# A change to a kernel

A Trainium2 kernel in raw Bass. Each change is traced through the code before it is run; then its result is given, and at the end why.

## The inputs

From the reference program:

~~~python
kernel_name = 'mk_xattn_ffn_d2_seqx_r2_54a787'
~~~

The reference program's inputs, by name, type and shape:

~~~text
x: float32 [2, 2048, 512]
ctx_1024: float32 [2, 128, 512]
itok_BxS_0_511: int32 [2, 2048]
L0_xattn_Wq: float32 [512, 512]
L0_xattn_Wkv: float32 [1024, 512]
L0_xattn_Wo: float32 [512, 512]
L0_ffn_rhs: float32 [512, 512]
L1_xattn_in_proj_weight: float32 [1536, 512]
L1_xattn_in_proj_bias: float32 [1536]
L1_xattn_out_w: float32 [512, 512]
L1_xattn_out_b: float32 [512]
L1_ffn_w_switch: float32 [512, 8]
L1_ffn_b_switch: float32 [8]
L1_ffn_w1: float32 [8, 512, 2048]
L1_ffn_b1: float32 [8, 2048]
L1_ffn_w2: float32 [8, 2048, 512]
L1_ffn_b2: float32 [8, 512]
~~~

## The kernel

This version passes the check below. Parts that the changes do not touch are left out, as marked.

~~~python
import numpy as np
import concourse.bass as bass
from concourse import mybir
from contextlib import ExitStack
P = 128
B, S, D = 2, 2048, 512
T = B * S
KEYS = 128
H, HD = 16, 32
KC = D // P
HPC = H // KC
SUP = 512
NSUB = SUP // P
# ... lines 14 to 16 left out
E, F = 8, 2048
CAP = T // 2 // E
RT = CAP // P
# ... lines 20 to 28 left out
UNITS = KC * NSUB
ROWS_BUF = 4
LAG = 3
XT_AT = (3, 4, 5, 6)
Q_AT = (8, 10, 13, UNITS)
PV_AT = tuple(NSUB * (m + 1) + LAG for m in range(KC - 1)) + (UNITS,)
TAIL_FROM, TAIL_STEP = (10, 9), (2, 1)
def tail_at(layer, j):
    return TAIL_FROM[layer] + TAIL_STEP[layer] * j
def build(nc, x, ctxT, segT, seg, wq0, wkv0, wo0, rhs, wqkv1, bq1, bk1, bv1, wo1, bo1,
# ... lines 39 to 49 left out
    with ctx:
# ... lines 51 to 68 left out
        w_stage = sb("w_stage", [P, KC, D], fp32)
# ... lines 70 to 91 left out
        xs = sb("xs", [P, NSUB, ROW], fp32)
# ... lines 93 to 164 left out
        ld_w = {n: sem("ld_" + n) for n in
# ... lines 166 to 170 left out
        wq_hi_done, wq_done, wo_hi_done, wo_done = (sem("wq_hi_done"), sem("wq_done"),
                                                    sem("wo_hi_done"), sem("wo_done"))
# ... lines 173 to 187 left out
        o_done, res_done = sem("o_done"), sem("res_done")
# ... lines 189 to 194 left out
        x2_store = [sem(f"x2_store{j}") for j in range(NSUB)]
# ... lines 196 to 211 left out
        def bodies(engine, L, emit, loads=False):
# ... lines 213 to 227 left out
        def at(i, value):
            return isinstance(i, int) and i == value
        def layers(L, i):
            return (1 if at(i, NSUP - 1) else L), (0 if at(i, 0) else L)
        X2_FIRST = 16 * E * RT // NSUB
# ... lines 233 to 248 left out
        def _(sp):
            def load(dst, src, s):
                sp.dma_start(dst, src).then_inc(s, 16)
            def chunked(w):
                return w.rearrange("(k p) n -> p k n", p=P)
            load(ctxT_sb, chunked(ctxT), ld_w["ctx"])
            load(wk_stage[0], chunked(wkv0[:, 0:D]), ld_w["wk0"])
            for dst, src in SMALL:
                load(dst, src, ld_w["small"])
            load(wv_stage[0], chunked(wkv0[:, D:2 * D]), ld_w["wv0"])
            for j in range(NSUB):
                load(xa[:, j, :], x_tiles[j, :, :], xa_load[j])
            load(w_stage[:, :, :], chunked(wq0), ld_w["wq0"])
            load(wk_stage[1], chunked(wqkv1[:, D:2 * D]), ld_w["wk1"])
            load(wv_stage[1], chunked(wqkv1[:, 2 * D:3 * D]), ld_w["wv1"])
            load(bv_sb, bv1.to_broadcast([P, D]), ld_w["bv"])
            w1_u = w1.rearrange("e (k p) (u f) -> e u p k f", p=P, u=NU)
            w2_u = w2.rearrange("e (u c p) d -> e u p c d", p=P, u=NU)
            def rows_load(e):
                wait(sp, e_T, RT * e)
                for r in range(RT):
                    load(tokn[:, r, :], slot_tiles[RT * e + r, :, 0:D], tokn_load)
            def result_loads(e):
                wait(sp, e_yout, RT * e)
                for r in range(RT):
                    load(tok[:, r, :], slot_tiles[RT * e + r, :, :], tok_load)
                load(b2_sb[:, :], b2[bass.ds(e, 1), :].to_broadcast([P, D]), b2_load)
            def w1_load(e, u):
                load(w1_raw[:, u, :, :], w1_u[e, u, :, :, :], w_load[0][u])
            def w2_load(e, u):
                load(w2_raw[:, u, :, :], w2_u[e, u, :, :, :], w_load[1][u])
            def unit_loads(e, u):
                wait(sp, e_h, UC * (NU * (e - 1) + u + 1))
                w1_load(e, u)
                wait(sp, w_lo_done, NU * (e - 1) + u + 1)
                w2_load(e, u)
            def expert(e, more, units=True):
                for u in range(NU):
                    if units:
                        unit_loads(e, u)
                if more:
                    rows_load(e + 1)
                result_loads(e)
            def load_xa(L, i, j):
                wait(sp, xT_done, NSUB * (NSUP * L + i - 1) + j + 1)
                if L == 1:
                    sp.wait_ge(x2_store[j], X2_FIRST + 16 * (i + 1))
                load(xa[:, j, :], (x_tiles, x2_tiles)[L][NSUB * i + j, :, :], xa_load[j])
            def load_xb(L, i, j):
                wait(sp, res_done, NSUB * (NSUP * L + i - 1) + j + 1)
                load(xb[:, j, :], (x_tiles, x2_tiles)[L][NSUB * i + j, :, :], xb_load[j])
            def body(L, i, front, middle, tail, batch):
                FL, TL = layers(L, i)
                if L == 1 and at(i, 0):
                    sp.wait_ge(wq_done, 2)
                    load(w_stage[:, :, :], chunked(wo1), ld_w["wo1"])
                if front and FL == 0:
                    wait(sp, hide_step, 2 * i + 1)
# ... lines 307 to 312 stand in the diff
                        load_xb(L, i, j)
                if L == 1 and at(i, NSUP - 1):
                    sp.wait_ge(q_done, KC * 2 * NSUP)
                    for u in range(NU // 2):
                        w1_load(0, u)
                        w2_load(0, u)
                    for u in range(NU // 2, NU):
                        w1_load(0, u)
                if L == 1 and at(i, NSUP):
                    sp.wait_ge(rows_done, UNITS * 2 * NSUP)
                    for u in range(NU // 2, NU):
                        w2_load(0, u)
                for j in range(NSUB):
                    if not isinstance(i, int) or i < NSUP - 2:
                        load_xa(L, i + 2, j)
                    elif L == 0:
                        load_xa(1, i + 2 - NSUP, j)
                if at(i, -1):
                    sp.wait_ge(wq_done, 1)
                    load(w_stage[:, :, :], chunked(wo0), ld_w["wo0"])
                if L == 0 and at(i, 0):
# ... lines 334 to 341 stand in the diff
                    for j in range(NSUB):
                        if TL == 0:
                            n = NSUB * (NSUP * L + i - 1) + j
                            sp.wait_ge(x2_done, n + 1)
                            load(x2_tiles[n, :, :], xs[:, j, 0:D], x2_store[j])
                        else:
                            n = NSUB * (i - 1) + j
                            sp.wait_ge(r_plain, n + 1)
                            load(out_tiles[n, :, :], xn[:, j, :], plain_store)
                if tail and TL == 1:
                    sp.wait_ge(slot_store, 16 * NSUB * i)
                    sp.sem_inc(xs_free, 1)
                if L == 1 and at(i, 0):
                    for j in range(NSUB):
                        sp.wait_ge(x2_store[j], X2_FIRST + 16 * NSUP)
                    sp.sem_inc(xs_free, 1)
                    sp.wait_ge(f_deq, NT)
                    load(bo_sb[:, :], bo1.to_broadcast([P, D]), ld_w["bo"])
            bodies(sp, 0, body, loads=True)
            bodies(sp, 1, body, loads=True)
            sp.wait_ge(slot_store, 16 * NT)
            sp.wait_ge(plain_store, PLAIN_ALL)
            rows_load(0)
            expert(0, True, units=False)
            with sp.Fori(1, E - 1) as e:
                expert(e, True)
            expert(E - 1, False)
        @block.gpsimd
        def _(pool):
            g = nc.gpsimd
            steps = [0]
            def step(ins):
                steps[0] += 1
                ins.then_inc(pool_step, 1)
                pool.wait_ge(pool_step, steps[0])
            step(g.memset(ident[:, :], 0.0))
            g.affine_select(out=ident[:, :], in_=ident[:, :], compare_op=ALU.not_equal, fill=1.0,
                            base=0, pattern=[[-1, P]], channel_multiplier=1).then_inc(consts_ready, 1)
            g.memset(kd_hi[:, :, :, :].bitcast(fp32), 0.0).then_inc(consts_ready, 1)
            g.memset(eps_half[:, :], -0.5)
            g.memset(minus_magic[:, :], -MAGIC)
            g.memset(carry[:, :], 0.0)
            g.memset(onesb[:, :], 1.0)
            step(g.memset(upto[:, :], 1.0))
            g.affine_select(out=upto[:, :], in_=upto[:, :], compare_op=ALU.is_ge, fill=0.0,
                            base=0, pattern=[[1, P]], channel_multiplier=-1)
            g.iota(key_num[:, :], pattern=[[0, 1]], base=0, channel_multiplier=1,
                   allow_small_or_imprecise_dtypes=True)
            g.iota(lane8[:, :], pattern=[[1, E]], base=0, channel_multiplier=0,
                   allow_small_or_imprecise_dtypes=True)
            g.iota(token_num[:, :], pattern=[[P, NT]], base=0, channel_multiplier=1).then_inc(consts_ready, 1)
            g.memset(xs[:, 1:NSUB, D:ROW], 0.0)
            def inverse_root(ve, mv, r, ready, count, mid, mid_count, done):
                wait_apart(pool, ready, count)
                g.tensor_scalar(ve[:, :], mv[:, :, 1], EPS, 0.0, ALU.add, ALU.add).then_inc(mid, 1)
                pool.wait_ge(mid, mid_count)
                n = ve.shape[1]
                g.tensor_tensor(r[:, :], ve[:, :], eps_half[:, 0:n], ALU.pow).then_inc(done, 1)
            def empty_slot():
                pool.wait_ge(v_done, 2 * B)
                step(g.memset(xs[:, 0, :], 0.0))
                g.iota(xs[:, 0, D:D + 1].bitcast(i32), pattern=[[0, 1]], base=NOWHERE,
                       channel_multiplier=0).then_inc(empty_row, 2)
            def body(L, i, front, middle, tail, batch):
                n, nf, nb = NSUP * L + i, NSUP * L + i + 1, NSUP * L + i - 1
                FL, TL = layers(L, i)
                if L == 0 and at(i, 0):
                    empty_slot()
                def bias_xb(j):
                    pool.wait_ge(xb_load[j], 16 * (nb + 1))
                    g.tensor_tensor(xb[:, j, :], xb[:, j, :], bo_sb[:, :], ALU.add).then_inc(xb_biased, 1)
                def normalise(u):
                    pool.wait_ge(inv_done, UNITS * n + u + 1)
                    pu = prow[:, u % ROWS_BUF, :].rearrange("p (g k) -> p g k", g=HPC)
                    g.tensor_tensor(pu, pu, inv[:, u % ROWS_BUF, :].unsqueeze(2).to_broadcast([P, HPC, KEYS]),
                                    ALU.mult).then_inc(norm_done, 1)
                for u in range(UNITS + 1):
                    if tail and TL == 1 and u < NSUB:
# ... lines 420 to 426 stand in the diff
                    if front and u == 1:
                        inverse_root(var_eps, mean_var, rstd, aggr, NSUB * (nf + 1), rstd_step, nf + 1, rstd_done)
                    if tail and u == 6:
                        inverse_root(t_var_eps, t_mean_var, t_rstd, t_aggr, NSUB * (nb + 1), t_rstd_step, nb + 1,
                                     t_rstd_done)
                    for j in range(NSUB):
                        if tail and TL == 0 and u == min(tail_at(0, j) + 2, UNITS):
                            pool.wait_ge(f_deq, NSUB * nb + j + 1)
                            g.tensor_tensor(xs[:, j, 0:D], xs[:, j, 0:D], xn[:, j, :], ALU.add).then_inc(x2_done, 1)
                if tail and TL == 1:
                    wait_apart(pool, r_slot, i)
                    for j in range(NSUB):
                        pool.indirect_dma_start(
                            slots_dram, bass.IndirectOffsetOnAxis(ap=slot[:, j:j + 1], axis=0),
                            xs[:, j, :], None, bounds_check=E * CAP - 1, oob_is_err=False).then_inc(slot_store, 16)
                if L == 1 and at(i, 0):
                    pool.wait_ge(ld_w["bo"], 16)
                    for j in range(NSUB):
                        pool.wait_ge(x2_store[j], X2_FIRST)
            bodies(pool, 0, body)
            bodies(pool, 1, body)
            def roots(e):
                inverse_root(e_var_eps, e_mean_var, e_rstd, e_aggr, RT * (e + 1), e_rstd_step, e + 1, e_rstd_done)
            def scatter(e):
                for r in range(RT):
                    wait_apart(pool, e_yout, RT * e + r + 1)
                    pool.indirect_dma_start(
                        out, bass.IndirectOffsetOnAxis(ap=tok_id[:, r:r + 1], axis=0),
                        y_sb[:, r, :], None, bounds_check=T - 1, oob_is_err=False).then_inc(y_store, 16)
            roots(0)
            pool.wait_ge(plain_store, PLAIN_ALL)
            with pool.Fori(0, E - 1) as e:
                roots(e + 1)
                scatter(e)
            scatter(E - 1)
            pool.wait_ge(y_store, 16 * E * RT)
        @block.scalar
        def _(act):
            a = nc.scalar
            def k_copy(L):
                for m in range(KC):
                    act.wait_ge(k_done, KC * L + m + 1)
                    bank = g_bank[m % 2][:, 0:B * KEYS]
                    if L == 0:
                        a.activation(kT[L][:, m // 2, m % 2, :], bank, ACT.Copy).then_inc(k_evac, 1)
                    else:
                        a.activation(kT[L][:, m // 2, m % 2, :], bank, ACT.Identity, bias=bk_sb[:, m:m + 1]).then_inc(k_evac, 1)
            def k_high(L, b):
                act.wait_ge(k_evac, KC * (L + 1))
                if L == 0:
                    act.wait_ge(consts_ready, 2)
                else:
                    act.wait_ge(rows_done, UNITS * NSUP_B * (b + 1))
                for g in range(HPC):
                    rows = slice(HD * g, HD * (g + 1))
                    a.activation(kd_hi[rows, b, :, cols128(g)].rearrange("p (a c) n -> p a c n", c=2),
                                 kT[L][rows, :, :, b * KEYS:(b + 1) * KEYS],
                                 ACT.Copy).then_inc(kd_hi_done, 1)
            act.wait_ge(ld_w["small"], 16 * len(SMALL))
            k_copy(0)
            k_high(0, 0)
            act.wait_ge(ld_w["wq0"], 16)
            a.activation(wq_hi[:, :, :], w_stage[:, :, :], ACT.Copy, scale=SCALE).then_inc(wq_hi_done, 1)
# ... lines 490 to 492 left out
            def body(L, i, front, middle, tail, batch):
                n, nf, nb = NSUP * L + i, NSUP * L + i + 1, NSUP * L + i - 1
                FL, TL = layers(L, i)
                def exps(u):
                    act.wait_ge(max_done, UNITS * n + u + 1)
                    wait(act, pT_done, UNITS * n + u + 1 - ROWS_BUF)
                    for g in range(HPC):
                        e = a.activation(prow[:, u % ROWS_BUF, cols128(g)], row_bank[u % 2][:, cols128(g)], ACT.Exp,
                                         bias=neg_max[:, u % ROWS_BUF, g:g + 1],
                                         accum_out=sums[:, u % ROWS_BUF, g:g + 1])
                    e.then_inc(exp_done, 1)
                def probs_copy(u):
                    m, j = divmod(u, NSUB)
                    act.wait_ge(pT_done, UNITS * n + u + 1)
                    if j == 0:
                        wait(act, pv_done, KC * n + m - 1)
                    a.activation(probs[:, HPC * (m % 2):HPC * (m % 2 + 1), cols128(j)],
                                 pT_bank[u % 2][:, :].rearrange("p (g t) -> p g t", g=HPC),
                                 ACT.Copy).then_inc(pT_evac, 1)
                def x_high(j):
                    act.wait_ge(xT_done, NSUB * nf + j + 1)
                    wait(act, q_done, KC * nf)
                    a.activation(xT_hi[:, :, cols128(j)], x_bank[j % 2][:, :].rearrange("p (k t) -> p k t", k=KC),
                                 ACT.Copy).then_inc(xT_hi_done, 1)
                def q_high(m):
                    act.wait_ge(q_done, KC * nf + m + 1)
                    if FL == 0:
                        a.activation(qT_hi[:, m, :], g_bank[m % 2][:, :], ACT.Copy).then_inc(q_hi_done, 1)
                    else:
                        a.activation(qT_hi[:, m, :], g_bank[m % 2][:, :], ACT.Identity,
                                     bias=bq_sb[:, m:m + 1]).then_inc(q_hi_done, 1)
                def c_high(m):
                    act.wait_ge(pv_done, KC * n + m + 1)
                    wait(act, o_done, NSUB * n)
                    a.activation(cT_hi[:, m, :], ctx_bank[:, :], ACT.Copy).then_inc(c_hi_done, 1)
                def integers(j):
                    act.wait_ge(f_round, NSUB * nb + j + 1)
                    a.activation(zb[:, :], xn[:, j, :], ACT.Identity, bias=minus_magic[:, 0:1]).then_inc(f_z, 1)
                def integers_copy(j):
                    act.wait_ge(f_zT, NSUB * nb + j + 1)
                    a.activation(zT[:, :, :], tail_bank[:, 0:D // 2].bitcast(bf16).rearrange("p (k t) -> p k t", k=KC),
                                 ACT.Copy).then_inc(f_zT_evac, 1)
                def route_copy(j):
                    act.wait_ge(r_T, NSUB * (i - 1) + j + 1)
                    a.activation(xrT[:, :, :], tail_bank[:, :].rearrange("p (k t) -> p k t", k=KC),
                                 ACT.Copy).then_inc(r_T_evac, 1)
                def logits_bias(j):
                    act.wait_ge(r_log, NSUB * (i - 1) + j + 1)
                    a.activation(logT[:, cols128(j)], tail_bank[0:E, 0:P], ACT.Identity,
                                 bias=bsw_sb[:, 0:1]).then_inc(r_log_evac, 1)
                for u in range(UNITS + 1):
                    for j in range(NSUB):
                        if front and u == XT_AT[j] + 1:
                            x_high(j)
                    for m in range(KC - 1):
                        if front and u == Q_AT[m] + 1:
                            q_high(m)
                    for j in range(NSUB):
                        if tail and u == tail_at(TL, j) + 1:
                            (integers_copy, route_copy)[TL](j)
                    for m in range(KC - 1):
                        if middle and u == PV_AT[m] + 1:
                            c_high(m)
                    for j in range(NSUB):
                        if tail and TL == 1 and u == tail_at(1, j) + 1:
                            logits_bias(j)
                    if middle and u >= LAG:
                        probs_copy(u - LAG)
                    if middle and u < UNITS:
                        exps(u)
                    for j in range(NSUB):
                        if tail and TL == 0 and u == tail_at(0, j) - 1:
                            integers(j)
                    if tail and TL == 1 and u == 14:
                        act.wait_ge(r_negtop, i)
                        a.activation(expl[:, :, :], expl[:, :, :], ACT.Exp).then_inc(r_exp, 1)
                    if L == 0 and at(i, 0) and u == 1:
                        act.wait_ge(ld_w["wo0"], 16)
                        a.activation(wo_hi[:, :, :], w_stage[:, :, :], ACT.Copy).then_inc(wo_hi_done, 1)
                    if L == 0 and at(i, NSUP - 1) and u == 0:
                        act.wait_ge(ld_w["wq1"], 16)
                        act.wait_ge(q_done, KC * NSUP)
                        a.activation(wq_hi[:, :, :], w_stage[:, :, :], ACT.Copy, scale=SCALE).then_inc(wq_hi_done, 1)
                    if L == 0 and at(i, NSUP - 1) and u == 3:
                        k_high(1, 0)
                    if L == 1 and at(i, 0) and u == 3:
                        k_high(1, 1)
                    if L == 1 and at(i, 0) and u == 6:
                        act.wait_ge(ld_w["wo1"], 16)
                        act.wait_ge(o_done, NSUB * NSUP)
                        a.activation(wo_hi[:, :, :], w_stage[:, :, :], ACT.Copy).then_inc(wo_hi_done, 1)
                if tail and TL == 0:
                    integers_copy(NSUB - 1)
                if middle:
                    probs_copy(UNITS - 2)
                if front:
                    q_high(KC - 1)
                if middle:
                    probs_copy(UNITS - 1)
                    c_high(KC - 1)
            bodies(act, 0, body)
            bodies(act, 1, body)
            def split_high(e, u):
                c = NU * e + u
                act.wait_ge(w_load[1][u], 16 * (e + 1))
                wait(act, e_y, c - 1)
                a.activation(w2_hi[:, u % 2, :, :], w2_raw[:, u, :, :], ACT.Copy).then_inc(w_hi_done, 1)
            def hidden(e, u):
                c = NU * e + u
                for f in range(UC):
                    act.wait_ge(e_h, UC * c + f + 1)
                    if f == 0:
                        wait(act, e_hlo, c - 1)
                    a.activation(hid[:, u % 2, f, :], hb_bank[f % 2][:, 0:CAP], ACT.Relu,
                                 bias=b1_sb[:, bass.ds(c * UC + f, 1)]).then_inc(e_relu, 1)
                act.wait_ge(e_relu, UC * (c + 1))
                wait(act, e_y, c - 1)
                a.activation(h_hi[:, u % 2, :, :], hid[:, u % 2, :, :], ACT.Copy).then_inc(e_hhi, 1)
            def rows_copy(e):
                for r in range(RT):
                    act.wait_ge(e_T, RT * e + r + 1)
                    a.activation(tT[:, :, cols128(r)], tt_bank[r][:, :].rearrange("p (k t) -> p k t", k=KC),
                                 ACT.Copy).then_inc(e_T_evac, 1)
            act.wait_ge(rows_done, UNITS * 2 * NSUP)
            split_high(0, 0)
            act.wait_ge(plain_store, PLAIN_ALL)
            act.wait_ge(slot_store, 16 * NT)
            rows_copy(0)
            def expert(e, more):
                for u in range(NU):
# ... lines 623 to 625 left out
                    elif more:
# ... lines 627 to 633 left out
        def _(dve):
# ... lines 635 to 662 left out
            v.scalar_tensor_tensor(wq_lo[:, :, :], w_stage[:, :, :], SCALE, wq_hi[:, :, :].bitcast(fp32),
# ... lines 664 to 666 left out
            dve.wait_ge(ld_w["small"], 16 * len(SMALL))
# ... lines 668 to 672 left out
            def rhs_maxima():
                dve.wait_ge(ld_w["rhs"], 16)
                v.tensor_reduce(xn[:, 0, :], w_stage[:, :, :].rearrange("p k n -> p n k"), AX.X, ALU.max,
# ... lines 676 to 681 left out
            def rhs_quantise(k):
                step(v.tensor_tensor(xn[:, 0, :], w_stage[:, k, :], xn[:, 1, :], ALU.mult))
                step(v.tensor_scalar(xn[:, 0, :], xn[:, 0, :], 127.0, -127.0, ALU.min, ALU.max))
                step(v.tensor_scalar(rq[:, k, :], xn[:, 0, :], MAGIC, MAGIC, ALU.add, ALU.subtract))
# ... lines 686 to 689 left out
            def body(L, i, front, middle, tail, batch):
                n, nf, nb = NSUP * L + i, NSUP * L + i + 1, NSUP * L + i - 1
                FL, TL = layers(L, i)
                def row_max(u):
                    dve.wait_ge(rows_done, UNITS * n + u + 1)
# ... lines 695 to 697 left out
                def row_sums(u):
                    b = u % ROWS_BUF
                    dve.wait_ge(exp_done, UNITS * n + u + 1)
                    if L == 0:
# ... lines 702 to 706 left out
                        dve.wait_ge(total_done, UNITS * i + u + 1)
# ... lines 708 to 723 left out
                def tail_norm(j):
                    if j == 0:
                        dve.wait_ge(t_rstd_done, nb + 1)
                        if TL == 1:
# ... lines 728 to 809 left out
                def hide():
                    dve.wait_ge(hide_wide, i + 2)
                    wait(dve, rows_done, UNITS * (i + 1))
# ... lines 813 to 823 left out
                def residual(j):
                    dve.wait_ge(o_done, NSUB * nb + j + 1)
                    if TL == 0:
                        dve.wait_ge(xb_load[j], 16 * (nb + 1))
                        dve.wait_ge(x2_store[j], X2_FIRST + 16 * nb)
                    else:
                        dve.wait_ge(xb_biased, NSUB * (i - 1) + j + 1)
                        dve.wait_ge(xs_free, i)
                    v.tensor_tensor(xs[:, j, 0:D], g_bank[j % 2][:, :], xb[:, j, :], ALU.add).then_inc(res_done, 1)
                for u in range(UNITS + 1):
                    if middle and u < UNITS:
                        row_max(u)
                    if front and FL == 0 and u == UNITS - 1:
                        hide()
                    if middle and u:
                        row_sums(u - 1)
                    for j in range(NSUB):
                        if front and u == XT_AT[j] + 1:
                            x_low(j)
                    for j in range(NSUB):
                        if front and u == (2, 2, 3, 4)[j]:
                            normalise(j)
                    if tail and 1 <= u <= NSUB:
                        residual(u - 1)
                    if front and u == 0:
                        for j in range(NSUB):
                            dve.wait_ge(xa_load[j], 16 * (nf + 1))
                            v.bn_stats(moments[:, j, :], xa[:, j, :]).then_inc(stats, 1)
                        moments_means(NSUB, moments, mean_var, stats, aggr, nf)
                    if tail and 2 <= u < 2 + NSUB:
                        j = u - 2
                        dve.wait_ge(res_done, NSUB * nb + j + 1)
                        v.bn_stats(t_moments[:, j, :], xs[:, j, 0:D]).then_inc(t_stats, 1)
                    if tail and u == 1 + NSUB:
                        moments_means(NSUB, t_moments, t_mean_var, t_stats, t_aggr, nb)
                    if front and FL == 0 and u == 1:
                        window_ends()
                    if front and FL == 0 and u == 6:
                        distances()
                    for m in range(KC):
                        if middle and m < KC - 1 and u == PV_AT[m] + 1:
                            c_low(m)
                        if front and m < KC - 1 and u == Q_AT[m] + 1:
                            q_low(m)
                    for j in range(NSUB):
                        if tail and TL == 0 and u == tail_at(0, j) + 1:
                            dequantise(j)
                        if tail and u == NSUB + 3 + TAIL_STEP[TL] * j:
                            tail_norm(j)
                            if TL == 0:
                                token_scale(j)
                        if tail and TL == 0 and u == NSUB + 4 + TAIL_STEP[0] * j:
                            quantise(j)
                    if tail and TL == 1 and u == 14:
                        choose()
                    if tail and TL == 1 and u == 16:
                        place_tokens()
                    if at(i, -1) and u == 3:
                        dve.wait_ge(ld_w["bv"], 16)
                        v_copy(1)
                    if L == 0 and at(i, 0):
                        if u == 2:
# ... lines 886 to 898 stand in the diff
                        v.scalar_tensor_tensor(wq_lo[:, :, :], w_stage[:, :, :], SCALE, wq_hi[:, :, :].bitcast(fp32),
                                               ALU.mult, ALU.subtract).then_inc(wq_done, 1)
                    if L == 0 and at(i, NSUP - 1) and u == 4:
                        k_low(1, 0)
                    if L == 1 and at(i, 0) and u == 4:
                        k_low(1, 1)
                    if L == 1 and at(i, 0) and u == 7:
                        dve.wait_ge(wo_hi_done, 2)
                        v.tensor_tensor(wo_lo[:, :, :], w_stage[:, :, :], wo_hi[:, :, :].bitcast(fp32),
                                        ALU.subtract).then_inc(wo_done, 1)
                if front:
                    q_low(KC - 1)
                if tail and TL == 0:
                    dequantise(NSUB - 1)
                if middle:
                    c_low(KC - 1)
                if tail and TL == 1:
                    for j in range(NSUB):
                        plain(j)
                if L == 1 and at(i, 0):
                    dve.wait_ge(f_deq, NT)
                    dve.sem_inc(tail_free, 1)
                    dve.sem_inc(plain_store, PLAIN_FIRST)
            bodies(dve, 0, body)
            bodies(dve, 1, body)
            def split_low(e, u):
                dve.wait_ge(w_hi_done, NU * e + u + 1)
                v.tensor_tensor(w2_lo[:, u % 2, :, :], w2_raw[:, u, :, :], w2_hi[:, u % 2, :, :].bitcast(fp32),
                                ALU.subtract).then_inc(w_lo_done, 1)
            def rows_norm(e):
                dve.wait_ge(tokn_load, 16 * RT * (e + 1))
                for r in range(RT):
                    v.bn_stats(e_moments[:, r, :], tokn[:, r, :]).then_inc(e_stats, 1)
                moments_means(RT, e_moments, e_mean_var, e_stats, e_aggr, e)
                dve.wait_ge(e_rstd_done, e + 1)
                for r in range(RT):
                    v.tensor_scalar(tokn[:, r, :], tokn[:, r, :], e_mean_var[:, r, 0:1], e_rstd[:, r:r + 1],
                                    ALU.subtract, ALU.mult).then_inc(e_xn, 1)
            def hidden_low(e, u):
                c = NU * e + u
                dve.wait_ge(e_hhi, c + 1)
                wait(dve, e_y, c - 1)
                v.tensor_tensor(h_lo[:, u % 2, :, :], hid[:, u % 2, :, :], h_hi[:, u % 2, :, :].bitcast(fp32),
                                ALU.subtract).then_inc(e_hlo, 1)
            def results(e):
                dve.wait_ge(e_y, NU * (e + 1))
                dve.wait_ge(b2_load, 16 * (e + 1))
                dve.wait_ge(tok_load, 16 * RT * (e + 1))
                wait(dve, y_store, 16 * RT * e)
                for r in range(RT):
                    v.tensor_tensor(y_sb[:, r, :], y_bank[r][:, :], b2_sb[:, :], ALU.add).then_inc(e_yb, 1)
                v.tensor_copy(tok_id[:, :], tok[:, :, D].bitcast(i32)).then_inc(e_id, 1)
                for r in range(RT):
                    dve.wait_ge(e_yb, RT * e + r + 1)
                    v.scalar_tensor_tensor(y_sb[:, r, :], y_sb[:, r, :], tok[:, r, D + 1:D + 2], tok[:, r, 0:D],
                                           ALU.mult, ALU.add).then_inc(e_yout, 1)
            split_low(0, 0)
            dve.wait_ge(plain_store, PLAIN_ALL)
            dve.wait_ge(slot_store, 16 * NT)
            rows_norm(0)
            def expert(e, more):
                for u in range(NU):
                    hidden_low(e, u)
                    if u < NU - 1:
                        split_low(e, u + 1)
                    elif more:
                        split_low(e + 1, 0)
                    if more and u == 1:
                        rows_norm(e + 1)
                results(e)
            expert(0, True)
            with dve.Fori(1, E - 1) as e:
                expert(e, True)
            expert(E - 1, False)
        @block.tensor
        def _(pe):
            t = nc.tensor
            def k_and_v(L):
                if L == 0:
                    pe.wait_ge(ld_w["ctx"], 16)
                pe.wait_ge(ld_w[f"wk{L}"], 16)
# ... lines 980 to 985 left out
                pe.wait_ge(ld_w[f"wv{L}"], 16)
# ... lines 987 to 997 left out
            def body(L, i, front, middle, tail, batch):
                n, nf, nb = NSUP * L + i, NSUP * L + i + 1, NSUP * L + i - 1
                FL, TL = layers(L, i)
                def scores(u):
# ... lines 1002 to 1009 left out
                    wait(pe, exp_done, UNITS * n + u - 1)
# ... lines 1011 to 1017 left out
                def probs_transpose(u):
                    pe.wait_ge(norm_done, UNITS * n + u + 1)
                    wait(pe, pT_evac, UNITS * n + u - 1)
# ... lines 1021 to 1023 left out
                def weighted(m):
                    pe.wait_ge(pT_evac, UNITS * n + NSUB * (m + 1))
# ... lines 1026 to 1040 left out
                def project_q(m):
# ... lines 1042 to 1044 left out
                    if m < 2 and tail:
                        pe.wait_ge(res_done, NSUB * nb + 3 + m)
                    elif m < 2 and middle:
                        pe.wait_ge(q_lo_done, KC * n + 3 + m)
                    elif m >= 2:
# ... lines 1050 to 1054 left out
                def project_out(j):
                    if j == 0:
                        pe.wait_ge(wo_done, TL + 1)
                        pe.wait_ge(c_lo_done, KC * nb + KC - 1)
                    if j < 2 and middle:
                        pe.wait_ge(q_lo_done, KC * n + 3 + j)
                    elif j < 2:
                        pe.wait_ge(res_done, NSUB * (nb - 1) + 3 + j)
                    else:
                        pe.wait_ge(res_done, NSUB * nb + j - 1)
                    for k in range(KC):
                        if j == 0 and k == KC - 1:
                            pe.wait_ge(c_lo_done, KC * (nb + 1))
                        mm = mm3(g_bank[j % 2][:, :], cT_hi[:, k, cols128(j)], cT_lo[:, k, cols128(j)],
                                 wo_hi[:, k, :], wo_lo[:, k, :], k == 0, k == KC - 1)
                    mm.then_inc(o_done, 1)
                def int8_transpose(j):
                    pe.wait_ge(f_z, NSUB * nb + j + 1)
                    if j:
                        pe.wait_ge(f_deq, NSUB * nb + j)
                    bank = tail_bank[:, 0:D // 2].bitcast(bf16)
                    for k in range(KC):
                        mm = t.transpose(bank[:, cols128(k)], zb[:, cols128(k)], identb[:, :])
                    mm.then_inc(f_zT, 1)
                def int8_product(j):
                    pe.wait_ge(f_zT_evac, NSUB * nb + j + 1)
                    for k in range(KC):
                        mm = t.matmul(tail_bank[:, :], zT[:, k, :], rq[:, k, :], start=(k == 0), stop=(k == KC - 1))
                    mm.then_inc(f_acc, 1)
                def route_transpose(j):
                    pe.wait_ge(txn_done, NSUB * nb + j + 1)
                    if j:
                        pe.wait_ge(r_log_evac, NSUB * (i - 1) + j)
                    else:
                        pe.wait_ge(tail_free, i)
                    for k in range(KC):
                        mm = t.transpose(tail_bank[:, cols128(k)], xn[:, j, cols128(k)], ident[:, :])
                    mm.then_inc(r_T, 1)
                def route_logits(j):
                    pe.wait_ge(r_T_evac, NSUB * (i - 1) + j + 1)
                    for k in range(KC):
                        mm = t.matmul(tail_bank[0:E, 0:P], wsw_sb[:, k, :], xrT[:, k, :],
                                      start=(k == 0), stop=(k == KC - 1))
                    mm.then_inc(r_log, 1)
                def logits_transpose():
                    wait_apart(pe, r_log_evac, NSUB * i)
                    for j in range(NSUB):
                        mm = t.transpose(tail_bank[:, E * j:E * (j + 1)], logT[:, cols128(j)], ident[0:E, 0:E])
                    mm.then_inc(r_lt, 1)
                def route_counts():
                    pe.wait_ge(r_hot, i)
                    for j in range(NSUB + 1):
                        for k in range(min(j, NSUB - 1) + 1):
                            full_tile = k < j
                            mm = t.matmul(counts[:, E * j:E * (j + 1)], (onesb if full_tile else upto)[:, :],
                                          onehot[:, k, :], start=(k == 0), stop=(k == min(j, NSUB - 1)))
                    mm.then_inc(r_cum, 1)
                for u in range(UNITS):
                    if middle:
                        scores(u)
                    for j in range(NSUB):
                        if tail and TL == 1 and u == tail_at(1, j) + 1:
                            route_logits(j)
                    if middle and u >= LAG:
                        probs_transpose(u - LAG)
                    for j in range(NSUB):
                        if tail and TL == 0 and u == tail_at(0, j) + 1:
                            int8_product(j)
                    if tail and u < NSUB:
                        project_out(u)
                    for j in range(NSUB):
                        if front and u == XT_AT[j]:
                            x_transpose(j)
                    for m in range(KC):
                        if front and u == Q_AT[m]:
                            project_q(m)
                    for j in range(NSUB):
                        if tail and u == tail_at(TL, j):
                            (int8_transpose, route_transpose)[TL](j)
                    for m in range(KC):
                        if middle and u == PV_AT[m]:
                            weighted(m)
                    if tail and TL == 1 and u == 13:
                        logits_transpose()
                    if tail and TL == 1 and u == 15:
                        route_counts()
                if middle:
                    probs_transpose(UNITS - LAG)
                if tail and TL == 0:
                    int8_transpose(NSUB - 1)
                if middle:
                    probs_transpose(UNITS - 2)
                if front:
                    project_q(KC - 1)
                if middle:
                    probs_transpose(UNITS - 1)
                if tail and TL == 0:
                    int8_product(NSUB - 1)
                if middle:
                    weighted(KC - 1)
            bodies(pe, 0, body)
            bodies(pe, 1, body)
            def rows_transpose(e):
                for r in range(RT):
                    pe.wait_ge(e_xn, RT * e + r + 1)
                    wait(pe, e_T_evac, RT * (e - 1) + r + 1)
                    for k in range(KC):
                        mm = t.transpose(tt_bank[r][:, cols128(k)], tokn[:, r, cols128(k)], ident[:, :])
                    mm.then_inc(e_T, 1)
            def hidden(e, u):
                c = NU * e + u
                pe.wait_ge(w_load[0][u], 16 * (e + 1))
                if u == 0:
                    pe.wait_ge(e_T_evac, RT * (e + 1))
                for f in range(UC):
                    wait(pe, e_relu, UC * c + f - 1)
                    for k in range(KC):
                        mm = t.matmul(hb_bank[f % 2][:, 0:CAP], w1_raw[:, u, k, cols128(f)], tT[:, k, :],
                                      start=(k == 0), stop=(k == KC - 1))
                    mm.then_inc(e_h, 1)
            def second(e, u):
                c = NU * e + u
                pe.wait_ge(w_lo_done, c + 1)
                pe.wait_ge(e_hlo, c + 1)
                if u == 0:
                    wait(pe, e_yb, RT * e)
                for r in range(RT):
# ... lines 1182 to 1231 left out
~~~

## The check

Each version is built for the chip and then run in the instruction-level simulator with its race detector on. The run must end, and the outputs must be finite and agree with the reference within bounds. A version can fail by a data race, a semaphore race, a deadlock, NaN or inf, wrong values, a read of memory that it has not written, or a refusal by the build. The simulator fills memory that was never written with NaN and refuses most reads of bytes that still belong to an earlier tile.

## Change 1, to the kernel above

~~~diff
--- before.py
+++ after.py
@@ -307,6 +307,8 @@
                     load(seg_row[:, :], seg[:, bass.ds((i + 1) * SUP, SUP)].to_broadcast([KEYS, SUP]), seg_load)
                 if middle:
                     if L == 0 and at(i, 0):
+                        sp.wait_ge(wo_done, 1)
+                        load(w_stage[:, :, :], chunked(rhs), ld_w["rhs"])
                         sp.wait_ge(v_done, 2 * B)
                         sp.wait_ge(kd_done, HPC * B)
                     for j in range(NSUB):
@@ -334,8 +336,6 @@
                     sp.wait_ge(empty_row, 2)
                     for n in range(E * RT):
                         load(slot_tiles[n, :, :], xs[:, 0, :], x2_store[n % NSUB])
-                    sp.wait_ge(wo_done, 1)
-                    load(w_stage[:, :, :], chunked(rhs), ld_w["rhs"])
                     sp.wait_ge(rhs_done, 1)
                     load(w_stage[:, :, :], chunked(wqkv1[:, 0:D]), ld_w["wq1"])
                 if tail:
@@ -420,7 +420,7 @@
                         bias_xb(u)
                     if middle and u:
                         normalise(u - 1)
-                    if L == 0 and at(i, 0) and u == 7:
+                    if L == 0 and at(i, 0) and u == 9:
                         pool.wait_ge(rhs_amax, 1)
                         g.partition_all_reduce(rscale[:, :], xn[:, 0, :], P,
                                                bass.bass_isa.ReduceOp.absmax).then_inc(rhs_all, 1)
@@ -886,13 +886,13 @@
                             dve.wait_ge(wo_hi_done, 1)
                             v.tensor_tensor(wo_lo[:, :, :], w_stage[:, :, :], wo_hi[:, :, :].bitcast(fp32),
                                             ALU.subtract).then_inc(wo_done, 1)
-                        elif u == 6:
+                        elif u == 7:
                             rhs_maxima()
-                        elif u == 9:
+                        elif u == 12:
                             rhs_scale()
-                        elif 11 <= u < 11 + KC:
-                            rhs_quantise(u - 11)
-                            if u == 10 + KC:
+                        elif u > UNITS - KC:
+                            rhs_quantise(u - UNITS + KC - 1)
+                            if u == UNITS:
                                 dve.sem_inc(rhs_done, 1)
                     if L == 0 and at(i, NSUP - 1) and u == 0:
                         dve.wait_ge(wq_hi_done, 2)
~~~

### Trace

1. The hunks, in order.
 - SP, body(0, 0): `sp.wait_ge(wo_done, 1)` and the `rhs` load into `w_stage` (`ld_w["rhs"]`) now stand before the `v_done`/`kd_done` waits and the `xb` loads.
 - SP, same body: the same pair is removed after the 16 empty-row stores. `wait_ge(rhs_done, 1)` and the `wq1` load stay.
 - Pool: `partition_all_reduce` (reads `xn[:, 0, :]`, writes `rscale`; `rhs_amax`, `rhs_all`) moves from u == 7 to u == 9.
 - DVE: `rhs_maxima` 6→7, `rhs_scale` 9→12, `rhs_quantise` from u = 11..14 to u > 12. `rhs_done` is raised at u == UNITS instead of u == 14.

2. Constants. D = 512, P = 128, so KC = 4. NSUB = 4, so UNITS = 16. CAP = 4096/2/8 = 256 and RT = 2. X2_FIRST = 16·8·2/4 = 64. T/SUP = 8 supers fit the printed use of NSUP.

3. Do the new DVE indices cover all four chunks? The DVE loop is `for u in range(UNITS + 1)`, so u reaches 16. `u > UNITS - KC` means u > 12, giving u = 13, 14, 15, 16. The argument is u - 16 + 4 - 1 = u - 13, giving 0, 1, 2, 3. u == 12 is taken by `rhs_scale` and u == 7 by `rhs_maxima`, both earlier arms. `if u == UNITS` fires at 16, after chunk 3. Every chunk is made once, in order, and `rhs_done` is raised once.

4. Is `w_stage` free when the earlier `rhs` load writes it? Its content is then `wo0`, loaded by SP in body -1 after `wq_done` 1. Its readers are ScalarE at body 0, u == 1 (`wo_hi` copy, raising `wo_hi_done`) and DVE at the arm `if u == 2`, which waits `wo_hi_done` 1, reads `w_stage`, and raises `wo_done` on that instruction. The load waits `wo_done` 1. ScalarE's read precedes DVE's through `wo_hi_done`, and DVE's completes before `wo_done`. The wait moved together with the load, so both reads are ordered before the DMA.

5. Did the load need the `v_done` or `kd_done` waits it now precedes? Those stand before the `xb` loads. `w_stage` is its own `sb` allocation, and the prologue loads `w_stage`, `wk_stage[1]` and `wv_stage[1]` with no wait between them. Nothing printed ties the V or K work to `w_stage`. The load's destination is guarded by step 4 alone.

6. Can SP now block on `wo_done` while DVE needs something SP issues later? Reaching the `wo_done` arm takes DVE through u = 0, 1 and 2 of body 0.
 - At u == 0: `xa_load[j]` ≥ 16·(nf + 1) = 32. The second `xa` load is `load_xa(0, 1, j)`, issued in body -1.
 - At u == 1: `window_ends` uses the segment row, loaded in body 0 above the new wait.
 - At u == 2: `normalise(0)` and `normalise(1)` depend on Pool's `inverse_root` at u == 1. Pool first runs `empty_slot`, whose wait is `v_done` 2·B. V of layer 1 is copied by DVE in body -1 at u == 3.
 - ScalarE's `wo_hi` copy needs `ld_w["wo0"]`, whose DMA SP issued in body -1.
 - No tail runs in body 0, so `xb_load` is not waited on.
 None of these needs the delayed `xb` loads, the `xa` loads for super 2, or the empty-row stores. The wait is met.

7. Are the delayed SP loads still in time? `xb` is first read by `residual` in body 1, with `xb_load[j]` ≥ 16. The `xa` loads for super 2 are needed in body 1's front. The empty-row stores give each `x2_store[j]` four increments of 16, equal to X2_FIRST = 64, and `residual` waits for that in body 1. All are issued before SP's wait on `rhs_done`.

8. Maxima and the reduction. DVE at u = 7 waits `ld_w["rhs"]` 16. SP issues that DMA straight after `wo_done`. Pool at u = 9 waits `rhs_amax` 1, but first performs `normalise(8)`, which needs `inv_done` 9 from `row_sums(8)` at DVE u = 9. Can DVE pass from 7 to 9 while Pool has not reduced? Yes: no rhs arm lies at 8..11. `row_max(9)` needs `scores(9)`, whose exponent wait is UNITS·0 + 8. `exps(8)` needs `pT_done` 5, hence `norm_done` 5, given by Pool at u = 5. Pool reaches its reduction.

9. `rhs_scale` at u = 12: its body is partly left out; by role it consumes `rscale` through `rhs_all`. Could Pool wait on DVE beyond u = 12 before reducing? Its last DVE need before the reduction is `inv_done` 9, raised at DVE u = 9. `rhs_amax` came at u = 7. The reduction is free to finish while DVE stands at 12, so there is no cycle.

10. Does PE or ScalarE need Pool work held behind the reduction in order to bring DVE to u = 12? `row_sums(11)` needs `exps(11)`, which needs `pT_done` 8, so `norm_done` 8, raised before Pool's u = 9 reduction. Pool then continues normally.

11. `xn[:, 0, :]` between Pool's read and DVE's overwrite: DVE first rewrites it in `rhs_quantise(0)` at u = 13, after `rhs_scale`. The relative order maxima, reduce, scale, quantise is kept. Chained writes inside `rhs_quantise` use `step(...)`, each numbered at trace time in program order, so moving them past other calls keeps increments and waits aligned.

12. Quantising now overlaps `hide()` at u == 15. Could `hide` use `xn`? Its body is mostly left out. In steady bodies `hide` also runs at u = 15 while the tail holds live data in `xn`: `integers(3)` reads `xn[:, 3, :]` at u = 15. `xn[:, 0, :]` is rewritten at the start of each chunk and `xn[:, 1, :]` is the only value carried across. The printed lines show no conflict there.

13. SP now sits on `rhs_done` until DVE u = 16 of body 0. Does DVE need an SP action from beyond it? The only added crossings are u = 15 and 16. `row_max(15)` and `hide` use `rows_done` 16, and `hide_wide` 2 concerns super 1, whose segment load was issued at the top of SP's body 0. `row_sums(15)` needs `exps(15)`, then `pT_done` 12. None awaits body 1 or `wq1`. The `wq1` data is first needed by ScalarE in body NSUP - 1 at u == 0, seven supers later.

14. Readers of the later results. `wq1` overwrites `w_stage` only after `rhs_done`, and chunk 3's read of `w_stage[:, 3, :]` completes inside its `step`. `rq` is first used by `int8_product(0)` in body 1 at u = 11, after `f_zT_evac`, which descends from body 1's `quantise` on DVE, behind the stepped writes of body 0. Tail writes to `xn` start at body 1, u = 7, on the same engine after those stepped reads. No consumer is overtaken.

15. Weighing. No fault was followed to a failure. The riskiest new access is the earlier DMA into `w_stage` over `wo0`, closed by `sp.wait_ge(wo_done, 1)` travelling with it. The riskiest new wait is SP's hold on `rhs_done` until u = 16, closed by the `xb`, `xa` and empty-row DMAs being issued ahead of it. A small doubt remains over the left-out bodies of `hide` and `rhs_scale`. The forecast is a pass.

Verdict before the run: it passes the check (chance of passing: 93 in 100).

### Result

The version failed with a data race.

~~~text
RaceCondition: Single-core race (core 0)
WRITE(xs) without proper synchronization with prior op READ(xs) that updates x2_store1 to 64, but this WRITE only waited on x2_store1 >= 48. The prior op is SDMA packets on HWDGE queue of SP (qSPDynamicHW) engines 0,1,2,3,4,5,6,7,8,9,10,11,12,13,14,15 (#46 on engine 0).
Prior Instruction I-112 :  SP DMACopy out=[dt.float32@slots_scratch_set+858624:[[516, 128], [1, 516]]] in=[dt.float32@xs_set:[[2064, 128], [1, 516]]] queue=qSPDynamicHW mode=Copy oob_is_err=True cce_op=AluOpType.bypass single_packet=False ant_dge_precooked=True  update:S[x2_store1]+=16
Current Instruction I-4774 : DVE TensorTensor wait:S[x2_store0]>=R[DVE_tmp_4771] out=[dt.float32@xs_set:[[2064, 128], [1, 512]]] in=[dt.float32@bank6_set:[[512, 128], [1, 512]], dt.float32@xb_set:[[2048, 128], [1, 512]]] op=AluOpType.add  update:S[res_done]++1
~~~

## Trying a fix

The write is `residual(0)` in DVE: rows of 512 at the start of `xs`, waiting on `x2_store0`. The prior op is an SP empty-row store; all 16 read `xs[:, 0, :]` but are counted on `x2_store[n % NSUB]`. `x2_store0` reaches `X2_FIRST` = 64 at store 12. Ring order then covers earlier reads, up to store 9, which took `x2_store1` to 48. Stores 13, 14 and 15 stay uncovered; 13 makes the 64. Before the change the `rhs` load followed these stores in the rings, so DVE's wait on `ld_w["rhs"]` covered their reads. Moving the load ahead removed that. DVE needs all four counts before its first `residual(0)`. Waiting beside `rhs_done` supplies them once, outside the loop, and keeps the early load. `residual(1)` to `residual(3)` write other rows.

~~~diff
--- before.py
+++ after.py
@@ -894,4 +894,6 @@
                             rhs_quantise(u - UNITS + KC - 1)
                             if u == UNITS:
+                                for store in x2_store:
+                                    dve.wait_ge(store, X2_FIRST)
                                 dve.sem_inc(rhs_done, 1)
                     if L == 0 and at(i, NSUP - 1) and u == 0:
~~~

DVE now sees 64 on all four semaphores before body 1, so every empty-row read precedes `residual(0)`. SP issues those stores before it waits on `rhs_done`, and their `xa` and `empty_row` waits are met earlier in body 0, so no cycle arises. Later increments of `x2_store` descend from body 1's residuals, after these waits. What remains is a second fault hidden by the first, perhaps in the left-out `hide` or `rhs_scale`; that risk looks small. Chance of passing: 91 in 100.

The patched version passed the check.

The run confirms the cure; the patched version was not run on a chip. "DVE needs all four counts" is too strong: by ring order, 64 on `x2_store[3]`, the count of store 15, would do; that was not run. "Up to store 9" holds for `x2_store1` alone: the order reaches store 11. `rhs_done`, and so the `wq1` load, now waits for the empty-row stores to complete.

## Why change 1 failed

The Trainium skill's DMA page says that a later descriptor's completion in one engine's queue shows that earlier ones have finished reading. Before the change, the wait in `rhs_maxima` protected `xs` by that rule.

On a chip the overlap is equally unordered, though DVE arrives about a body later. Residual data could enter columns 0:D of empty slots; the `NOWHERE` id stays, so damage to the outputs is unclear (not run).

The trace in hindsight. Step 7 went wrong. It counted "each `x2_store[j]` four increments of 16" and said "`residual` waits for that in body 1", then closed on "All are issued before SP's wait on `rhs_done`". Two things went unchecked. `residual(j)` waits only for its own `x2_store[j]`, while the source of every store is `xs[:, 0, :]`, so `residual(0)` has to come after all sixteen. Issue is also not completion. Step 15 then named the DMA into `w_stage` as the riskiest new access and forecast a pass, while the access left open was the write of `residual(0)` to `xs`. Its issue argument for the hold on `rhs_done` is sound as to progress; it does not order the reads of `xs`.

Step 4 asked only whether `w_stage` was free for the moved load. No step asked what the load's old place behind the stores had ordered for `dve.wait_ge(ld_w["rhs"], 16)`. Listing the DVE waits before `residual(0)` would have shown the gap: `xb_load[0]` ≥ 16 and `xa_load[j]` ≥ 48 come from loads SP issues before the stores, and `x2_store[0]` reaches only n = 12. The chunk indices of step 3 and the wait order of step 6 hold.

To carry over. When a DMA is moved ahead of others on its queue, check what its completion wait was ordering for them. Where one buffer's readers signal several semaphores, check that its next writer is ordered after every read, whether by each count or by ring order.
